# A change to a kernel

A Trainium2 kernel in raw Bass. Each change is traced through the code before it is run; then its result is given, and at the end why.

## The inputs

From the reference program:

~~~python
kernel_name = 'mk_perceiver_d2_seqx_r8_75a08e'
~~~

The reference program's inputs, by name, type and shape:

~~~text
x: float32 [8, 32, 256]
ctx_2048: float32 [8, 512, 256]
mask_BxS2_bk0: bool [8, 512]
L0_xattn_ln_w: float32 [256]
L0_xattn_ln_b: float32 [256]
L0_xattn_wq: float32 [2048, 256]
L0_xattn_wq_scale: float32 []
L0_xattn_q_in_scale: float32 [256]
L0_xattn_wqx: float32 [2048, 256]
L0_xattn_wqx_scale: float32 []
L0_xattn_qx_in_scale: float32 [256]
L0_xattn_wk: float32 [1024, 256]
L0_xattn_wk_scale: float32 []
L0_xattn_k_in_scale: float32 [256]
L0_xattn_wv: float32 [1024, 256]
L0_xattn_wv_scale: float32 []
L0_xattn_v_in_scale: float32 [256]
L0_xattn_w_kv_x: float32 [2048, 256]
L0_xattn_qln_w: float32 [128]
L0_xattn_qln_b: float32 [128]
L0_xattn_kln_w: float32 [128]
L0_xattn_kln_b: float32 [128]
L0_xattn_qxln_w: float32 [128]
L0_xattn_qxln_b: float32 [128]
L0_xattn_kxln_w: float32 [128]
L0_xattn_kxln_b: float32 [128]
L0_xattn_wproj: float32 [256, 4096]
L0_xattn_proj_w_scale: float32 []
L0_xattn_proj_in_scale: float32 []
L0_xattn_proj_smooth: float32 [4096]
L0_attn_Wxproj: float32 [129, 256]
L0_attn_Winproj: float32 [64, 256]
L0_attn_Woutproj: float32 [256, 64]
L0_attn_conv_w: float32 [256, 1, 4]
L0_attn_conv_b: float32 [256]
L0_attn_A_log: float32 [64]
L0_attn_D: float32 [256]
L0_ffn_Wr: float32 [256, 8]
L0_ffn_Wg: float32 [8, 256, 256]
L0_ffn_Wu: float32 [8, 256, 256]
L0_ffn_Wd: float32 [8, 256, 256]
L1_attn_Wq: float32 [256, 256]
L1_attn_Wk: float32 [256, 64]
L1_attn_Wv: float32 [256, 64]
L1_attn_Wo: float32 [256, 256]
L1_ffn_lut: float32 [16]
L1_ffn_gate_idx: int32 [688, 256]
L1_ffn_up_idx: int32 [688, 256]
L1_ffn_down_idx: int32 [256, 688]
~~~

## The kernel

This version passes the check below. Parts that the changes do not touch are left out, as marked.

~~~python
from contextlib import ExitStack
import concourse.bass as bass
from concourse import mybir
fp32 = mybir.dt.float32
fp32r = mybir.dt.float32r
bf16 = mybir.dt.bfloat16
u16 = mybir.dt.uint16
u8 = mybir.dt.uint8
i32 = mybir.dt.int32
ALU = mybir.AluOpType
ACT = mybir.ActivationFunctionType
AX = mybir.AxisListType.X
DS = bass.DynSlice
B, S, C, NK = 8, 32, 256, 512
T = B * S
TT, CT, KT = T // 128, C // 128, NK // 128
G, HPG, D = 8, 2, 128
NH = G * HPG
NCH = 6
VARIANT = [0, 0, 1, 3, 3, 2]
# ... lines 21 to 27 stand in the diff
LUTN = 16
NLUT = 3 * CT * IPAD
FP8_MAX = 448.0
# ... lines 31 to 39 left out
NVEC = _n
CONST, _n = {}, 0
for _name, _w in [("ident", 128), ("ones", 128), ("center", 128), ("cos", T), ("sin", T), ("iota", LUTN)]:
    CONST[_name] = slice(_n, _n + _w)
    _n += _w
# ... lines 45 to 51 stand in the diff
    ("ctx_hi0", CT * NK, FRONT, LOOP), ("beta", NH * T, FRONT, LOOP), ("qtmp", 2560, FRONT, LOOP),
    ("wch", 2 * CT * 1024, FRONT, FRONT), ("raw", 2 * TT * 1024, FRONT, FRONT), ("lnT", CT * T, FRONT, FRONT),
    ("xs", 4 * CT * T, FRONT, FRONT), ("zlnT", 8 * T, FRONT, FRONT), ("uT", 8 * T, FRONT, FRONT),
# ... lines 55 to 61 stand in the diff
    ("ssm", 3400, TAIL, TAIL), ("gateup", 2 * 2 * CT * C, TAIL, TAIL), ("down", NE * CT * C, TAIL, TAIL),
    ("moe", 2 * 2 * CT * T, TAIL, TAIL),
    ("ffn", 2 * IT * T, LATE, LATE), ("rot", 2 * 2 * 512 + 2 * 2 * 128 + 2 * 128 + 4 * C, LATE, LATE),
    ("rotact", 4 * 1024, LATE, LATE), ("probs", 2 * TT * NK, LATE, LATE),
]
def place():
    at, done = {}, []
    for name, words, first, last in WORDS:
# ... lines 70 to 76 left out
        at[name] = spot
# ... lines 78 to 83 left out
RING_AT, RING_OWNER = {}, []
# ... lines 85 to 90 left out
def build(nc, io, out):
    ctx = ExitStack()
    with ctx:
        at, words = place()
        size = {name: w for name, w, _, _ in WORDS}
        size["A"], at["A"] = size["A_first"] + size["A_last"], at["A_first"]
        def tensor(name, dtype):
            with ExitStack() as stack:
                if at[name]:
# ... lines 100 to 106 stand in the diff
            return ctx.enter_context(nc.semaphore(name))
        def buf(name, *dims, skip=0, dtype=fp32):
            n = 1
            for d in dims:
                n *= d
            wide = {fp32: 1, fp32r: 1, i32: 1, bf16: 2, u8: 4}[dtype]
            v = tensors[name, dtype if dtype == fp32r else fp32][:, skip:skip + -(-n // wide)]
            if dtype not in (fp32, fp32r):
                v = v.bitcast(dtype)
            if len(dims) == 2:
                return v.rearrange("p (a b) -> p a b", a=dims[0])
            if len(dims) == 3:
                return v.rearrange("p (a b c) -> p a b c", a=dims[0], b=dims[1])
            return v
        def bank(n, *dims):
            v = PS[:, n * 512:(n + 1) * 512]
            if len(dims) == 2:
                return v[:, 0:dims[0] * dims[1]].rearrange("p (a b) -> p a b", a=dims[0])
            if len(dims) == 3:
                return v[:, 0:dims[0] * dims[1] * dims[2]].rearrange("p (a b c) -> p a b c", a=dims[0], b=dims[1])
            return v
        consts, vec = buf("consts", NCONST), buf("vec", NVEC)
# ... lines 129 to 132 left out
        ident, ones = const("ident"), const("ones")
        _at = [0]
        def small(*dims):
            n = 1
            for d in dims:
                n *= d
            v = buf("small", *dims, skip=_at[0])
            _at[0] += n
            return v
        st, mv = small(NH, 6), small(NH, 2)
# ... lines 143 to 151 stand in the diff
        logit, eq, cand = small(TT, NE), small(TT, NE), small(TT, NE)
        oh = [small(TT, NE), small(TT, NE)]
        top, best, gate2, prob = small(2, TT), small(2, TT), small(2, TT), small(2, TT)
# ... lines 155 to 161 stand in the diff
        ld_const, ld_x, ld_wkn, ld_wkT, ld_wvT = (sem(n) for n in ("ld_const", "ld_x", "ld_wkn", "ld_wkT", "ld_wvT"))
        ld_chunk = [sem("ld_chunk0"), sem("ld_chunk1")]
        ld_wpc, ld_wpx = sem("ld_wpc"), sem("ld_wpx")
        ld_idx = [sem("ld_idx0"), sem("ld_idx1"), sem("ld_idx2")]
        dve_step, act_step, pool_step = sem("dve_step"), sem("act_step"), sem("pool_step")
        ln_var, ln_rstd, ln_done = sem("ln_var"), sem("ln_rstd"), sem("ln_done")
        low_full, low_read = sem("low_full"), {"act": sem("low_read_act"), "dve": sem("low_read_dve")}
        u_ready = sem("u_ready")
        rounded, catc_odd = sem("rounded"), sem("catc_odd")
        wpx_hi_ready, wpx_split = sem("wpx_hi_ready"), sem("wpx_split")
        wk_hi_ready, wk_split, wpc_hi_ready, wpc_split = (sem(n) for n in ("wk_hi_ready", "wk_split", "wpc_hi_ready",
                                                                           "wpc_split"))
        ctx_hi_ready, ctx_split, A_hi_ready, A_split = (sem(n) for n in ("ctx_hi_ready", "ctx_split", "A_hi_ready",
                                                                         "A_split"))
        pbd_zero, z_act, deviations, y_core = (sem(n) for n in ("pbd_zero", "z_act", "deviations", "y_core"))
        xs_ready, wk_centered, bk_ready = sem("xs_ready"), sem("wk_centered"), sem("bk_ready")
        proj_full, proj_read = sem("proj_full"), sem("proj_read")
        z_ready = sem("z_ready")
        ring_full = sem("ring_full")
        ring_read = {"act": sem("ring_read_act"), "dve": sem("ring_read_dve")}
        shifted_core, exp_core, pbd_ready, catc_even = (sem(n) for n in ("shifted_core", "exp_core", "pbd_ready",
# ... lines 183 to 189 stand in the diff
            "shifted", "p_ready", "psum_ready", "sum_full", "r_ready", "pctx", "px_ready"))
        v_full, v_read, catx_ready, proj_out = (sem(n) for n in ("v_full", "v_read", "catx_ready", "proj_out"))
        idx_ready, lut_term = sem("idx_ready"), sem("lut_term")
        lut_added = [sem("lut_added0"), sem("lut_added1"), sem("lut_added2")]
        class Steps:
# ... lines 195 to 200 left out
            def loop(self, i, first, per):
                self.start, self.per, self.first = self.base + self.k, per, first
                self.base, self.k = (i - first) * per + self.start, 0
# ... lines 204 to 206 left out
        def newton(dve, step, r, r0, v, t):
            step(nc.vector.tensor_tensor(t, r0, r0, ALU.mult))
            step(nc.vector.scalar_tensor_tensor(t, t, -0.5, v, ALU.mult, ALU.mult))
            step(nc.vector.scalar_tensor_tensor(r, t, 1.5, r0, ALU.add, ALU.mult))
# ... lines 211 to 221 left out
        def act_rstd(act, step, n, k, src=None, scale=1.0):
# ... lines 223 to 247 left out
        wkc = buf("wkc", G, C)
        wkT, wvT = buf("wkT", CT, G * D), buf("wvT", CT, G * D)
        wch = [buf("wch", CT, 1024), buf("wch", CT, 1024, skip=2048)]
# ... lines 251 to 253 left out
        lnT, xs = buf("lnT", CT, T), buf("xs", 4, CT, T)
        zlnT, uT, kT, v = buf("zlnT", 8, T), buf("uT", 8, T), buf("kT", G, T), buf("v", TT, 1024)
# ... lines 256 to 261 left out
        catc = buf("catc", NH, T)
        assert at["A_last"] == at["A_first"] + NH * C
        A = buf("A", B, CT, NH * S)
        beta = buf("beta", NH, T)
        ctxT = [buf("ctxT_ring", CT, NK), buf("ctxT_ring", CT, NK, skip=CT * NK)]
        keysr = [buf("ctx_ring", KT, C), buf("ctx_ring", KT, C, skip=KT * C)]
        sS = [buf("s", KT, NK), buf("s", KT, NK, skip=KT * NK)]
        sq = buf("sq", 1024, dtype=bf16)
        mx, nm, R = buf("vecs", 512), buf("vecs", 512, skip=512), buf("vecs", 512, skip=1536)
        diag = buf("vecs", 4, 128, skip=1024)
        ps2 = buf("vecs", 2, 512, skip=2048)
        px = buf("px", CT, NH, 64)
        catx = buf("catx", NH, T, dtype=fp32r)
        idx = buf("idx", 3, CT * IPAD, dtype=u8)
        lutt = buf("luttmp", 3, CT * IPAD)
# ... lines 277 to 283 stand in the diff
        A_hi = buf("qtmp", CT, NK, skip=1280, dtype=fp32r)
        A_lo = buf("A", B, CT, NH * S, dtype=fp32r)
        wpc_hi = [buf("kT", 8, C, dtype=fp32r), buf("xs", 8, C, dtype=fp32r)]
# ... lines 287 to 319 stand in the diff
                    nc.tensor.matmul(o, x_hi, hi[:, c, :], start=c == 0, stop=False)
                    nc.tensor.matmul(o, x_hi, lo[:, c, :], start=False, stop=False)
                    last = nc.tensor.matmul(o, x_lo, hi[:, c, :], start=False, stop=c == CT - 1)
                return last
# ... lines 324 to 330 stand in the diff
            def spread(b):
# ... lines 332 to 349 stand in the diff
                    if j == 0 and i % 4 == 0:
                        pe.wait_ge(wpx_split, i // 4 + 1)
                    cat = catx[:, i, j * 128:j * 128 + 128]
                    nc.tensor.matmul(bank(j)[:, 0:C], cat, wpx_hi[:, i, :], start=i == 0, stop=False)
                    last = nc.tensor.matmul(bank(j)[:, 0:C], cat, wpx_lo[:, i, :], start=False, stop=i == NH - 1)
# ... lines 355 to 382 stand in the diff
            project_out(1, range(8, NH), 8)
        def loop_act(act, self_step):
            def split_A(b):
                if not (isinstance(b, int) and b == 0):
                    act.wait_ge(st_full, 4 * b)
                if isinstance(b, int):
                    part = A[:, b, :, :]
                else:
                    part = A[:, DS(b, 1), :, :].rearrange("p o c m -> p (o c) m")
                    nc.scalar.activation(nt[:, 27:28], ones[:, 0:1], ACT.Copy)
                nc.scalar.activation(A_hi, part, ACT.Copy).then_inc(A_hi_ready, 1)
# ... lines 394 to 456 stand in the diff
            for q in which:
                m = q % 3
                jc, jl = CONST["iota"].start + q // 3, COL["lut"].start + q // 3
                first = isinstance(e0, int) and e0 + q // 3 == 0
                if first:
                    nc.vector.wait_ge(idx_ready, m + 1)
                elif not (isinstance(e0, int) and e0 + q // 3 == 1):
                    nc.vector.wait_ge(lut_added[m], 16 * (e0 + q // 3 - 1))
                nc.vector.tensor_scalar(lutw[:, m, :] if first else lutt[:, m, :], idx[:, m, :], consts[:, DS(e0 + jc, 1)],
                                        vec[:, DS(e0 + jl, 1)], ALU.is_equal, ALU.mult).then_inc(lut_term, 1)
        def add(pool, e0, which):
            for q in which:
# ... lines 469 to 520 stand in the diff
                    part, lo = A[:, b, :, :], A_lo[:, b, :, :]
                else:
                    part, lo = (v[:, DS(b, 1), :, :].rearrange("p o c m -> p (o c) m") for v in (A, A_lo))
                nc.vector.tensor_tensor(lo, part, A_hi, ALU.subtract).then_inc(A_split, 1)
            def lo_of_context(b, k):
                dve.wait_ge(ctx_hi_ready, b + 1)
                nc.vector.tensor_tensor(ctx_lo[k], ctxT[k], ctx_hi[k], ALU.subtract).then_inc(ctx_split, 1)
            def sums(b, k):
                dve.wait_ge(p_ready, b + 1)
                if not (isinstance(b, int) and b == 0):
# ... lines 531 to 554 stand in the diff
                if k == 0 and not (isinstance(b, int) and b == 0):
                    dve.wait_ge(v_full, b)
                for c in range(CT):
                    nc.vector.tensor_tensor(px[:, c, :, k * S:(k + 1) * S], bank(5 + c, NH, S),
# ... lines 559 to 565 stand in the diff
            def quantize_values(p, hf):
                heads = slice(8 * hf, 8 * hf + 8)
                dve.wait_ge(v_read, 2 * p + hf + 2)
                self_step(nc.vector.tensor_scalar(y_q, y_q, FP8_MAX, -FP8_MAX, ALU.min, ALU.max))
                dst = catx[:, heads, DS(2 * S * p, 2 * S)]
                self_step(nc.vector.tensor_scalar(e_q.bitcast(u16), y_q.bitcast(u16), 0x7F80,
                                                  None, ALU.bitwise_and))
                self_step(nc.vector.tensor_scalar(m_q, e_q, FP8_MIN_NORMAL, ROUND, ALU.max,
                                                  ALU.mult))
                self_step(nc.vector.tensor_tensor(t_q, y_q, m_q, ALU.add))
                nc.vector.tensor_tensor(dst, t_q.rearrange("p (a q) -> p a q", a=8),
                                        m_q.rearrange("p (a q) -> p a q", a=8), ALU.subtract)\
                    .then_inc(catx_ready, 1)
# ... lines 579 to 612 stand in the diff
                                                   bank(5 + c, NH, S)[:, 8 * hf:8 * hf + 8, :],
                                                   R[:, m].rearrange("p (a q) -> p a q", a=8), ALU.mult)
                last.then_inc(px_ready, 1)
            for hf in range(2):
                read_values(3, hf)
                quantize_values(3, hf)
                if hf == 0:
                    dve.wait_ge(proj_out, 1)
# ... lines 621 to 881 left out
        def turn_heads(copy, quadrants, done):
            for b4 in quadrants:
                src = bank(4 + b4, TT, 4, S)
# ... lines 885 to 888 left out
        def tail_act(act, step):
# ... lines 890 to 917 left out
            for j in range(TT):
                act.wait_ge(sc_shift, j + 1)
                nc.scalar.activation(pr[:, j, :], pr[:, j, :], ACT.Exp, bias=amax[:, j:j + 1],
                                     accum_out=asum[:, j:j + 1]).then_inc(sc_exp, 1)
                act.wait_ge(pt_full, j + 1)
                nc.scalar.activation(pT[:, j, :], bank(2 + j), ACT.Copy).then_inc(pt_ready, 1)
            act_rstd(act, step, TT, 10)
            act.wait_ge(qkv_full, 6)
            nc.scalar.activation(vr, bank(5, TT, 128), ACT.Copy).then_inc(v_ready, 1)
            for half in range(2):
                act.wait_ge(rsc_shift, half + 1)
                r = rs_[:, 16 * half:16 * half + 16, :]
                nc.scalar.activation(r, r, ACT.Exp, scale=0.25).then_inc(rsc_exp, 1)
# ... lines 931 to 937 left out
        def tail_pool(pool, step):
            pool.wait_ge(loop_over, 3)
            nc.gpsimd.memset(hpad[:, :, :, 0:3], 0.0).then_inc(hpad_zero, 1)
            for c in range(CT):
                last = nc.gpsimd.tensor_tensor(diagD[:, c, :], ident, col("ssm_d", c).broadcast_to([128, 128]), ALU.mult)
            last.then_inc(diag_d, 1)
# ... lines 944 to 949 stand in the diff
                token_norm(dve, step, x, h, 6 + k).then_inc(ln_done, 1)
                dve.wait_ge(turned, k)
            dve.wait_ge(proj_out, 2)
# ... lines 953 to 1006 left out
            nc.vector.tensor_tensor(gate2[:, 1, :], top[:, 1, :], top[:, 0, :], ALU.subtract).then_inc(gap_ready, 1)
# ... lines 1008 to 1022 left out
            def add_expert(e, k):
                dve.wait_ge(down_full, e + 1)
                dve.wait_ge(moe_added, e + 1)
                o = bank(4 + k, TT, C)
                for j in range(TT):
                    last = nc.vector.scalar_tensor_tensor(x[:, j, :], o[:, j, :],
                                                          mixw.rearrange("p j e -> p (j e)")[:, DS(e + j * NE, 1)],
# ... lines 1030 to 1036 stand in the diff
            with dve.Fori(1, 4) as i:
# ... lines 1038 to 1045 stand in the diff
            nc.vector.memset(nt[:, 29:30], 0.0).then_inc(x_ready, 1)
            norm(3)
            nc.vector.tensor_copy(hT, bank(6, CT, T)).then_inc(hT_ready, 1)
            for j in range(TT):
                dve.wait_ge(sc_full, j + 1)
                step(nc.vector.scalar_tensor_tensor(pr[:, j, :], bank(j), C ** -0.5, negm[:, j, :], ALU.mult, ALU.add))
                nc.vector.tensor_reduce(amax[:, j:j + 1], pr[:, j, :], AX, ALU.max, negate=True).then_inc(sc_shift, 1)
# ... lines 1053 to 1071 left out
            for half in range(2):
                dve.wait_ge(rsc_full, half + 1)
                m = slice(16 * half, 16 * half + 16)
                src = PS[:, 1024 * half:1024 * half + 1024].rearrange("p (g q) -> p g q", g=2)[:, :, 0:256]
                step(nc.vector.transpose(rs_[:, m, :].rearrange("p (g a) q -> p g (a q)", g=2), src))
                step(nc.vector.tensor_reduce(amax[:, m], rs_[:, m, :], AX, ALU.max))
                nc.vector.tensor_tensor(rs_[:, m, :], rs_[:, m, :], amax[:, m].unsqueeze(2).broadcast_to([128, 16, 32]),
                                        ALU.subtract).then_inc(rsc_shift, 1)
# ... lines 1080 to 1103 left out
        def _(sp):
            sp.dma_start(x, io["x"]).then_inc(ld_x, 16)
            sp.dma_start(vec, io["vectors"]).then_inc(ld_const, 16)
            sp.dma_start(consts, io["consts"]).then_inc(ld_const, 16)
            sp.dma_start(wch[0], io["chunks"][0]).then_inc(ld_chunk[0], 16)
            sp.dma_start(wkn, io["wk_nat"]).then_inc(ld_wkn, 16)
            sp.dma_start(wch[1], io["chunks"][1]).then_inc(ld_chunk[1], 16)
            sp.dma_start(wkT, io["wkT"]).then_inc(ld_wkT, 16)
            for n in range(2, NCH):
                sp.wait_ge(proj_full, 4 * (n - 1))
                sp.dma_start(wch[n % 2], io["chunks"][n]).then_inc(ld_chunk[n % 2], 16)
                if n == 3:
                    for b in range(2):
                        sp.dma_start(ctxT[b], io["ctxT"][b]).then_inc(ld_ctxT[b], 16)
                        sp.dma_start(keysr[b], io["ctx"][b]).then_inc(ld_ctx[b], 16)
# ... lines 1119 to 1124 left out
            def load_ctxT(b, k):
                sp.wait_ge(st_full, 4 * b - 4)
                sp.dma_start(ctxT[k], io["ctxT"][DS(b, 1)].rearrange("o p c n -> (o p) c n")).then_inc(ld_ctxT[k], 16)
            def load_ctx(b, k):
# ... lines 1129 to 1140 stand in the diff
            tail_sync(sp)
        @block.tensor
        def _(pe):
# ... lines 1144 to 1156 left out
            def project(n):
                pe.wait_ge(xs_ready, SCALED.index(VARIANT[n]) + 1)
                pe.wait_ge(ld_chunk[n % 2], 16 * (n // 2 + 1))
                for q in range(4):
                    j, hf = q // 2, q % 2
# ... lines 1162 to 1194 left out
            def scores(n):
                low = n == 4
                if low:
                    pe.wait_ge(low_read["act"], 4)
                else:
                    pe.wait_ge(ring_read["act"], reads("act", RING_AT["turn3"] + 4))
                for i in range(4):
                    o = bank(i if low else ring("scores3", i), TT, 256)
                    for j in range(TT):
                        last = nc.tensor.matmul(o[:, j, :], kT[:, 4 * low + i, j * 128:j * 128 + 128],
                                                zq[low][:, 2 * i:2 * i + 2, j * 128:j * 128 + 128],
                                                start=True, stop=True)
                    last.then_inc(low_full if low else ring_full, 1)
            def mix(n):
                low = n == 4
                pe.wait_ge(pbd_ready, n - 2)
                pe.wait_ge(proj_read, 24)
                for i in range(4):
                    g = 4 * low + i
                    o = bank(i if low else ring("mix3", i), HPG, T)
                    for j in range(TT):
                        last = nc.tensor.matmul(o[:, :, j * 128:j * 128 + 128], v[:, j, g * D:(g + 1) * D],
                                                pbd[low][:, 2 * i + j, :, :], start=True, stop=True)
                    last.then_inc(low_full if low else ring_full, 1)
# ... lines 1219 to 1254 left out
        def _(act):
# ... lines 1256 to 1263 left out
            def read_chunk(n):
                for q in range(4):
                    j, hf = q // 2, q % 2
# ... lines 1267 to 1276 left out
                    nc.scalar.activation(dst[:, j, hf * 512:hf * 512 + 512], bank(q), ACT.Copy,
                                         scale=col("w_scale", VARIANT[n])).then_inc(proj_read, 1)
# ... lines 1279 to 1523 left out
def kernel(**inputs):
# ... lines 1525 to 1533 left out
    X, M = "L0_xattn_", "L0_attn_"
# ... lines 1535 to 1552 left out
    consts = np.ascontiguousarray(np.concatenate([
        np.eye(128), np.ones((128, 128)), np.eye(128) - 1.0 / D, cos, sin,
        np.broadcast_to(np.arange(LUTN)[None, :], (128, LUTN))], 1).astype(f32))
# ... lines 1556 to 1578 left out
        "consts": consts, "vectors": vectors, "x": tiles(a["x"].reshape(T, C)),
        "wk_nat": wkv[:1024].reshape(G, D, C).transpose(1, 0, 2).reshape(128, G * C),
        "chunks": np.stack([tiles(w.T) for w in chunks]),
        "wkT": tiles(wkv[:1024].T), "wvT": tiles(wkv[1024:].T), "wproj": tiles(a[X + "wproj"].T),
# ... lines 1583 to 1602 left out
~~~

## The check

Each version is built for the chip and then run in the instruction-level simulator with its race detector on. The run must end, and the outputs must be finite and agree with the reference within bounds. A version can fail by a data race, a semaphore race, a deadlock, NaN or inf, wrong values, a read of memory that it has not written, or a refusal by the build. The simulator fills memory that was never written with NaN and refuses most reads of bytes that still belong to an earlier tile.

## Change 1, to the kernel above

~~~diff
--- before.py
+++ after.py
@@ -21,7 +21,7 @@
 SCALED = [0, 1, 3, 2]
 EPS = 1e-5
 SSM = 64
-TURN = 2 * (16 + 3 + 3) + 8
+TURN = 2 * (3 + 2 + 2 + 1 + 1) + 8
 NE = 8
 INTER, IPAD = 688, 768
 IT = IPAD // 128
@@ -45,7 +45,7 @@
 NCONST = _n
 FRONT, LOOP, TAIL, LATE = range(4)
 WORDS = [
-    ("consts", NCONST, FRONT, LATE), ("vec", NVEC, FRONT, LATE), ("small", 1008, FRONT, LATE),
+    ("consts", NCONST, FRONT, LATE), ("vec", NVEC, FRONT, LATE), ("small", 1200, FRONT, LATE),
     ("x", TT * C, FRONT, LATE), ("core", TT * C, FRONT, LATE), ("A_first", NH * C, FRONT, TAIL),
     ("A_last", NH * C, FRONT, LOOP), ("ctxT_ring", 2 * CT * NK, FRONT, LOOP), ("ctx_ring", 2 * KT * C, FRONT, LOOP),
     ("wkT", CT * G * D, FRONT, LOOP), ("wvT", CT * G * D, FRONT, LOOP), ("wkc", G * C, FRONT, LOOP),
@@ -55,7 +55,7 @@
     ("kT", G * T, FRONT, FRONT), ("v", TT * 1024, FRONT, FRONT), ("attn", 1024, FRONT, FRONT),
     ("catc", NH * T, FRONT, FRONT),
     ("s", 2 * KT * NK, LOOP, LOOP), ("sq", 512, LOOP, LOOP), ("vecs", 6 * NK, LOOP, LOOP),
-    ("px", CT * NH * 64, LOOP, LOOP), ("ctx_hi1", CT * NK, LOOP, LOOP), ("catx", NH * T, LOOP, TAIL),
+    ("px", CT * NH * 64, LOOP, LOOP), ("betaT", 4 * T, LOOP, LOOP), ("ctx_hi1", CT * NK, LOOP, LOOP), ("catx", NH * T, LOOP, TAIL),
     ("luttmp", 3 * CT * IPAD, LOOP, TAIL), ("lutw", NLUT, LOOP, LATE), ("idx", NLUT // 4, LOOP, LATE),
     ("keysT", CT * B * NK, TAIL, LATE), ("keys", B * KT * C, TAIL, LATE), ("mask", 2 * TT * NK, TAIL, LATE),
     ("h", TT * C, TAIL, LATE), ("hT", CT * T, TAIL, LATE), ("maskraw", TT * NK // 4, TAIL, TAIL),
@@ -100,7 +100,7 @@
                     stack.enter_context(nc.sbuf_tensor(f"below_{name}_{dtype}", [128, at[name]], fp32))
                 return stack.enter_context(nc.sbuf_tensor(f"{name}_{dtype}", [128, size[name]], dtype))
         tensors = {(name, fp32): tensor(name, fp32) for name in size}
-        for name in ("wkc", "wkT", "ctx_hi0", "ctx_hi1", "ctxT_ring", "qtmp", "kT", "xs", "wch", "catc", "A", "catx", "A_first"):
+        for name in ("wkc", "wkT", "ctx_hi0", "ctx_hi1", "ctxT_ring", "qtmp", "kT", "xs", "wch", "catc", "A", "catx", "A_first", "beta"):
             tensors[name, fp32r] = tensor(name, fp32r)
         PS = ctx.enter_context(nc.psum_tensor("PS", [128, 4096], fp32))
         def sem(name):
@@ -143,9 +143,9 @@
         var, rs0, rs, nt = small(32), small(32), small(32), small(32)
         inv_scale, inv_smooth = small(4 * CT), small(2 * NH)
         amax, asum = small(32), small(32)
-        ssq, krs0 = small(2, G), small(2, G)
-        kvar, krs, knt, eps = small(G), small(G), small(G), small(1)
-        mcol = small(4)
+        ssq, krs0, krs = small(2, KT, G), small(KT, G), small(2, KT, G)
+        kvar, knt, eps = small(KT, G), small(KT, G), small(1)
+        mcol, mbeta, mshift = small(4), small(4), small(4)
         pscale = small(1)
         negA = small(1)
         nbias = small(NH)
@@ -155,7 +155,7 @@
         mixw, mixt = small(TT, NE), small(TT, NE)
         iota8, wide = small(TT, NE), small(128)
         attends = small(TT)
-        assert _at[0] <= 1008, _at
+        assert _at[0] <= 1200, _at
         x = buf("x", TT, C)
         core = buf("core", TT, C)
         h, hT = buf("h", TT, C), buf("hT", CT, T)
@@ -183,7 +183,8 @@
                                                                          "catc_even"))
         front_over, loop_over = sem("front_over"), sem("loop_over")
         ld_ctxT, ld_ctx = [sem("ld_ctxT0"), sem("ld_ctxT1")], [sem("ld_ctx0"), sem("ld_ctx1")]
-        kx_full, sq_ready, krstd_ready = (sem(n) for n in ("kx_full", "sq_ready", "krstd_ready"))
+        kx_full, sq_ready, krstd_ready, krs_ready, beta_turned = (sem(n) for n in ("kx_full", "sq_ready", "krstd_ready",
+                                                                                   "krs_ready", "beta_turned"))
         st_full, scaled, sum_read, mxf_ready, tr_full, m_ready, diag_ready, mb_full = (sem(n) for n in (
             "st_full", "scaled", "sum_read", "mxf_ready", "tr_full", "m_ready", "diag_ready", "mb_full"))
         shifted, p_ready, psum_ready, sum_full, r_ready, pctx, px_ready = (sem(n) for n in (
@@ -277,7 +278,8 @@
         idx_raw = buf("luttmp", 3, CT * IPAD, dtype=i32)
         lutw = buf("lutw", 3, CT * IPAD)
         wpx = buf("A_first", NH, C)
-        wpx_lo, wpx_hi = buf("A_first", NH, C, dtype=fp32r), buf("A", NH, C, skip=NH * C, dtype=fp32r)
+        wpx_lo, wpx_hi = buf("A_first", NH, C, dtype=fp32r), buf("beta", NH, C, dtype=fp32r)
+        betaT = buf("betaT", 4, T)
         wk_hi, wk_lo = buf("wkc", CT, G * D, dtype=fp32r), buf("wkT", CT, G * D, dtype=fp32r)
         ctx_hi = [buf("ctx_hi0", CT, NK, dtype=fp32r), buf("ctx_hi1", CT, NK, dtype=fp32r)]
         ctx_lo = [buf("ctxT_ring", CT, NK, skip=k * CT * NK, dtype=fp32r) for k in range(2)]
@@ -287,33 +289,44 @@
         wpc_lo, catc_r = buf("wch", NH, C, dtype=fp32r), buf("catc", NH, T, dtype=fp32r)
         SCALE = D ** -0.5
         def loop_pe(pe):
-            def step(b, k, pair=None, prev=True):
+            def step(b, k, pair=None, prev=True, more=True):
+                scores(b, k)
+                if prev:
+                    mix(b - 1, 1 - k, 0)
+                maxima(b)
+                if prev:
+                    mix(b - 1, 1 - k, 1)
+                    total(b - 1)
+                spread(b)
+                if pair is not None:
+                    values(pair, 0)
+                    values(pair, 1)
+                if more:
+                    keys(b + 1, 1 - k)
+            def scores(b, k):
+                pe.wait_ge(ctx_split, b + 1)
+                pe.wait_ge(A_split, b + 1)
+                if not (isinstance(b, int) and b < 2):
+                    pe.wait_ge(sum_read, b - 1)
+                for t in range(KT):
+                    n = 4 * b + t
+                    if t == 1 and k == 0 and not (isinstance(b, int) and b == 0):
+                        pe.wait_ge(v_read, b - 1)
+                    if not (isinstance(b, int) and n < 2):
+                        pe.wait_ge(scaled, n - 1)
+                    lo = A_lo[:, b, :, :] if isinstance(b, int) else A_lo[:, DS(b, 1), :, :].rearrange(
+                        "p o c m -> p (o c) m")
+                    product(bank(2 + t % 2), k, t, A_hi, lo).then_inc(st_full, 1)
+            def keys(b, k):
                 pe.wait_ge(ctx_split, b + 1)
                 for t in range(KT):
                     n = 4 * b + t
                     for hf in range(2):
-                        if not (prev is False and t == 0):
+                        if not (isinstance(b, int) and n == 0):
                             pe.wait_ge(sq_ready, 2 * n + hf - 1)
                         last = product(bank(hf), k, t, wk_hi[:, :, hf * 512:hf * 512 + 512],
                                        wk_lo[:, :, hf * 512:hf * 512 + 512])
                         last.then_inc(kx_full, 1)
-                    if not (prev is False and t < 2):
-                        pe.wait_ge(scaled, n - 1)
-                    if t == 0:
-                        pe.wait_ge(A_split, b + 1)
-                    lo = A_lo[:, b, :, :] if isinstance(b, int) else A_lo[:, DS(b, 1), :, :].rearrange(
-                        "p o c m -> p (o c) m")
-                    product(bank(2 + t % 2), k, t, A_hi, lo).then_inc(st_full, 1)
-                    if prev and t == 0:
-                        maxima(b - 1)
-                        if pair is not None:
-                            values(pair, 0)
-                    if prev and t == 1:
-                        spread(b - 1)
-                    if pair is not None and t == 2:
-                        values(pair, 1)
-                if prev:
-                    mix(b - 1, 1 - k)
             def product(o, k, t, hi, lo):
                 for c in range(CT):
                     x_hi, x_lo = (v[k][:, c, t * 128:t * 128 + 128] for v in (ctx_hi, ctx_lo))
@@ -324,7 +337,7 @@
             def maxima(b):
                 pe.wait_ge(mxf_ready, b + 1)
                 if not (isinstance(b, int) and b == 0):
-                    pe.wait_ge(sum_read, b)
+                    pe.wait_ge(shifted, b)
                 for j in range(4):
                     last = nc.tensor.transpose(bank(4, 4, 128)[:, j, :], mx[:, j * 128:j * 128 + 128], ident)
                 last.then_inc(tr_full, 1)
@@ -332,18 +345,20 @@
                 pe.wait_ge(diag_ready, b + 1)
                 nc.tensor.matmul(bank(4), ones, diag.rearrange("p a q -> p (a q)"), start=True,
                                  stop=True).then_inc(mb_full, 1)
-            def mix(b, k):
-                pe.wait_ge(p_ready, b + 1)
-                pe.wait_ge(ld_ctx[k], 8 * (b - k) + 16)
-                if not (isinstance(b, int) and b == 0):
-                    pe.wait_ge(px_ready, 2 * b)
-                for c in range(CT):
-                    for t in range(KT):
-                        last = nc.tensor.matmul(bank(5 + c), keysr[k][:, t, c * 128:c * 128 + 128], sS[k][:, t, :],
-                                                start=t == 0, stop=t == KT - 1)
-                    last.then_inc(pctx, 1)
+            def mix(b, k, c):
+                if c == 0:
+                    pe.wait_ge(p_ready, b + 1)
+                    pe.wait_ge(ld_ctx[k], 8 * (b - k) + 16)
+                    if not (isinstance(b, int) and b == 0):
+                        pe.wait_ge(px_ready, 2 * b)
+                for t in range(KT):
+                    last = nc.tensor.matmul(bank(5 + c), keysr[k][:, t, c * 128:c * 128 + 128], sS[k][:, t, :],
+                                            start=t == 0, stop=t == KT - 1)
+                last.then_inc(pctx, 1)
+            def total(b):
                 pe.wait_ge(psum_ready, b + 1)
-                nc.tensor.matmul(bank(4), ones, ps2[:, 0, :], start=True, stop=True).then_inc(sum_full, 1)
+                pe.wait_ge(scaled, 4 * KT * 2 - 1 if isinstance(b, int) and b == B - 1 else 4 * b + 7)
+                nc.tensor.matmul(bank(2), ones, ps2[:, 0, :], start=True, stop=True).then_inc(sum_full, 1)
             def project_out(j, heads, after):
                 pe.wait_ge(catx_ready, after)
                 for i in heads:
@@ -355,28 +370,35 @@
                 if i == NH - 1:
                     last.then_inc(proj_out, 1)
             def values(p, hf):
-                if isinstance(p, int):
+                if isinstance(p, int) and p == 3:
                     pe.wait_ge(px_ready, 4 * p + 3 + hf)
                 elif hf == 0:
                     pe.wait_ge(px_ready, 4 * p + 4)
-                pe.wait_ge(v_read, 2 * p + hf + 1)
+                if hf == 0:
+                    pe.wait_ge(v_read, 2 * p + 1)
+                else:
+                    pe.wait_ge(scaled, 4 * B if isinstance(p, int) and p == 3 else 8 * p + 16)
                 for g in range(4 * hf, 4 * hf + 4):
                     for c in range(CT):
-                        last = nc.tensor.matmul(bank(7)[:, (g % 4) * 128:(g % 4 + 1) * 128],
+                        last = nc.tensor.matmul(bank(3 if hf else 7)[:, (g % 4) * 128:(g % 4 + 1) * 128],
                                                 wvT[:, c, g * D:(g + 1) * D], px[:, c, 2 * g:2 * g + 2, :],
                                                 start=c == 0, stop=c == CT - 1)
                 last.then_inc(v_full, 1)
             pe.wait_ge(wk_split, 1)
             pe.wait_ge(ld_wvT, 16)
+            keys(0, 0)
             step(0, 0, prev=False)
             step(1, 1)
-            with pe.Fori(1, 4) as i:
+            with pe.Fori(1, 3) as i:
                 step(2 * i, 0)
                 step(2 * i + 1, 1, pair=i - 1)
-            maxima(7)
-            spread(7)
-            mix(7, 1)
+            step(6, 0)
+            step(7, 1, pair=2, more=False)
+            pe.wait_ge(sq_ready, 8 * B)
             project_out(0, range(NH), 4)
+            mix(7, 1, 0)
+            total(7)
+            mix(7, 1, 1)
             values(3, 0)
             values(3, 1)
             project_out(1, range(8), 7)
@@ -394,63 +416,71 @@
             def split_context(b, k):
                 act.wait_ge(ld_ctxT[k], 8 * (b - k) + 16)
                 nc.scalar.activation(ctx_hi[k], ctxT[k], ACT.Copy).then_inc(ctx_hi_ready, 1)
-            def step(b, k, prev=True, more=True):
-                for t in range(KT):
-                    n = 4 * b + t
-                    k2 = t % 2
-                    if not (prev is False and t < 2):
-                        act.wait_ge(scaled, n - 1)
-                    for hf in range(2):
-                        act.wait_ge(kx_full, 2 * n + hf + 1)
-                        if not (prev is False and t == 0):
-                            act.wait_ge(sq_ready, 2 * n + hf - 1)
-                        for g in range(4):
-                            last = nc.scalar.activation(sq[:, (4 * hf + g) * D:(4 * hf + g + 1) * D], bank(hf)[:, g * D:(g + 1) * D], ACT.Square,
-                                                        accum_out=ssq[:, k2, 4 * hf + g:4 * hf + g + 1])
-                        last.then_inc(sq_ready, 1)
-                        if prev and t == 1 and hf == 0:
-                            spread_rows(b - 1)
-                    act.wait_ge(sq_ready, 2 * n + 2)
-                    self_step(nc.scalar.activation(krs0[:, k2, :], ssq[:, k2, :], ACT.Ln, scale=1.0 / D, bias=eps))
-                    nc.scalar.activation(krs0[:, k2, :], krs0[:, k2, :], ACT.Exp, scale=-0.5)\
-                        .then_inc(krstd_ready, 1)
-                    if prev and t == 2:
-                        exponentials(b - 1, 1 - k)
-                    if more and t == 1:
-                        split_context(b + 1, 1 - k)
+            def squares(b, k, t):
+                n = 4 * b + t
+                if t == 0 and not (isinstance(b, int) and b < 2):
+                    act.wait_ge(krs_ready, b - 1)
+                for hf in range(2):
+                    act.wait_ge(kx_full, 2 * n + hf + 1)
+                    if not (isinstance(b, int) and n == 0):
+                        act.wait_ge(sq_ready, 2 * n + hf - 1)
+                    for g in range(4):
+                        last = nc.scalar.activation(sq[:, (4 * hf + g) * D:(4 * hf + g + 1) * D],
+                                                    bank(hf)[:, g * D:(g + 1) * D], ACT.Square,
+                                                    accum_out=ssq[:, k, t, 4 * hf + g:4 * hf + g + 1])
+                    last.then_inc(sq_ready, 1)
+            def key_rstd(b, k):
+                act.wait_ge(sq_ready, 8 * b + 8)
+                if not (isinstance(b, int) and b == 0):
+                    act.wait_ge(krs_ready, b)
+                self_step(nc.scalar.activation(krs0, ssq[:, k], ACT.Ln, scale=1.0 / D, bias=eps))
+                nc.scalar.activation(krs0, krs0, ACT.Exp, scale=-0.5).then_inc(krstd_ready, 1)
+            def step(b, k, prev=True, more=True, next_context=True):
                 if more:
                     split_A(b + 1)
+                spread_rows(b)
                 if prev:
                     inverse(b - 1)
+                if next_context:
+                    split_context(b + 2, k)
+                if more:
+                    squares(b + 1, 1 - k, 0)
+                exponentials(b, k)
+                if more:
+                    for t in range(1, KT):
+                        squares(b + 1, 1 - k, t)
+                    key_rstd(b + 1, 1 - k)
             def spread_rows(b):
                 act.wait_ge(m_ready, b + 1)
                 for j in range(4):
-                    last = nc.scalar.activation(diag[:, j, :], ident, ACT.Copy, scale=mcol[:, j:j + 1])
+                    last = nc.scalar.activation(diag[:, j, :], ident, ACT.Copy, scale=mshift[:, j:j + 1])
                 last.then_inc(diag_ready, 1)
             def exponentials(b, k):
                 act.wait_ge(shifted, b + 1)
                 nc.scalar.activation(sS[k], sS[k], ACT.Exp, scale=SCALE).then_inc(p_ready, 1)
             def inverse(b):
                 act.wait_ge(sum_full, b + 1)
-                self_step(nc.scalar.activation(R, bank(4), ACT.Ln))
+                self_step(nc.scalar.activation(R, bank(2), ACT.Ln))
                 nc.scalar.activation(R, R, ACT.Exp, scale=-1.0).then_inc(r_ready, 1)
             split_A(0)
+            split_context(1, 1)
+            for t in range(KT):
+                squares(0, 0, t)
+            key_rstd(0, 0)
             step(0, 0, prev=False)
             step(1, 1)
             with act.Fori(1, 3) as i:
-                self_step.loop(i, 1, 10)
+                self_step.loop(i, 1, 4)
                 step(2 * i, 0)
                 step(2 * i + 1, 1)
                 self_step.over(2)
-            step(6, 0)
-            step(7, 1, more=False)
+            step(6, 0, next_context=False)
             act.wait_ge(ld_wpx, 16)
-            act.wait_ge(st_full, 4 * B)
+            act.wait_ge(beta_turned, 1)
             for i in range(4):
                 nc.scalar.activation(wpx_hi[:, 4 * i:4 * i + 4, :], wpx[:, 4 * i:4 * i + 4, :], ACT.Copy)\
                     .then_inc(wpx_hi_ready, 1)
-            spread_rows(7)
-            exponentials(7, 1)
+            step(7, 1, more=False, next_context=False)
             inverse(7)
             nc.scalar.activation(nt[:, 31:32], nt[:, 0:1], ACT.Copy).then_inc(loop_over, 1)
         def terms(e0, which):
@@ -469,52 +499,59 @@
                 m = q % 3
                 pool.wait_ge(lut_term, 3 * e0 + q + 1)
                 pool.dma_start(lutw[:, m, :], lutt[:, m, :], accum_op=ALU.add).then_inc(lut_added[m], 16)
+        LUT_LOOP = 36
         def loop_pool(pool, self_step):
             for m in range(3):
                 pool.wait_ge(ld_idx[m], 16)
                 nc.gpsimd.tensor_copy(idx[:, m, :], idx_raw[:, m, :]).then_inc(idx_ready, 1)
-            add(pool, 0, range(3, 3 * LUTN))
+            add(pool, 0, range(3, LUT_LOOP))
             self_step(nc.gpsimd.memset(nt[:, 30:31], 0.0))
             nc.gpsimd.memset(nt[:, 30:31], 0.0).then_inc(loop_over, 1)
         def loop_dve(dve, self_step):
-            def step(b, k, pair=None, prev=True, more=True):
+            def step(b, k, entry=0, first=(), then=(), last=(), pair=None, prev=True, more=True, next_context=True):
                 for t in range(KT):
                     n = 4 * b + t
-                    dve.wait_ge(sq_ready, 2 * n + 2)
-                    self_step(nc.vector.tensor_scalar(kvar, ssq[:, t % 2, :], 1.0 / D, EPS, ALU.mult, ALU.add))
-                    dve.wait_ge(krstd_ready, n + 1)
-                    newton(dve, self_step, krs, krs0[:, t % 2, :], kvar, knt)
                     dve.wait_ge(st_full, n + 1)
-                    if t == 0 and prev and not (isinstance(b, int) and b < 2):
+                    if t == 0 and not (isinstance(b, int) and b < 2):
                         dve.wait_ge(pctx, 2 * b - 2)
                     nc.vector.tensor_tensor(sS[k][:, t, :].rearrange("p (g q) -> p g q", g=G), bank(2 + t % 2, G, 64),
-                                            krs.unsqueeze(2).broadcast_to([128, G, 64]), ALU.mult)\
+                                            krs[:, k, t, :].unsqueeze(2).broadcast_to([128, G, 64]), ALU.mult)\
                         .then_inc(scaled, 1)
-                    if prev and t == 0:
-                        maxima(b - 1)
                     if t > 0:
                         dve.wait_ge(scaled, n + 1)
-                        self_step(nc.vector.tensor_tensor(mx, sS[k][:, 0, :] if t == 1 else mx, sS[k][:, t, :], ALU.max))
-                    if t == 3:
-                        nc.vector.tensor_tensor(mx, mx, beta[:, :, DS(b * S, S)], ALU.add).then_inc(mxf_ready, 1)
-                    if pair is not None and t == 1:
-                        read_values(pair, 0)
-                    if prev and t == 1:
-                        shift(b - 1, 1 - k)
-                    if pair is not None and t == 3:
-                        read_values(pair, 1)
-                    if more and t == 2:
-                        lo_of_context(b + 1, 1 - k)
-                    if more and t == 3:
-                        lo_of_A(b + 1)
-                    if prev and t == 3:
-                        sums(b - 1, 1 - k)
-                    if pair is not None and t in (1, 3):
-                        quantize_values(pair, t // 2)
-                    if prev:
-                        table_terms(b, k, t)
+                        top = nc.vector.tensor_tensor(mx, sS[k][:, 0, :] if t == 1 else mx, sS[k][:, t, :], ALU.max)
+                        if t < KT - 1:
+                            self_step(top)
+                        else:
+                            top.then_inc(mxf_ready, 1)
+                if more:
+                    lo_of_A(b + 1)
+                terms(entry, first)
+                maxima(b)
+                terms(entry, then)
+                shift(b, k)
                 if prev:
                     normalise(b - 1, 1 - k)
+                if pair is not None:
+                    read_values(pair, 0)
+                    quantize_values(pair, 0)
+                if next_context:
+                    lo_of_context(b + 2, k)
+                terms(entry, last)
+                if pair is not None:
+                    read_values(pair, 1)
+                    quantize_values(pair, 1)
+                sums(b, k)
+                if more:
+                    key_scale(b + 1, 1 - k)
+            def key_scale(b, k):
+                dve.wait_ge(sq_ready, 8 * b + 8)
+                self_step(nc.vector.tensor_scalar(kvar, ssq[:, k], 1.0 / D, EPS, ALU.mult, ALU.add))
+                dve.wait_ge(krstd_ready, b + 1)
+                self_step(nc.vector.tensor_tensor(knt, krs0, krs0, ALU.mult))
+                self_step(nc.vector.scalar_tensor_tensor(knt, knt, -0.5, kvar, ALU.mult, ALU.mult))
+                nc.vector.scalar_tensor_tensor(krs[:, k], knt, 1.5, krs0, ALU.add, ALU.mult).then_inc(krs_ready, 1)
+                dve.wait_ge(krs_ready, b + 1)
             def lo_of_A(b):
                 dve.wait_ge(A_hi_ready, b + 1)
                 if isinstance(b, int):
@@ -531,24 +568,19 @@
                     dve.wait_ge(sum_full, b)
                 self_step(nc.vector.tensor_tensor(ps2, sS[k][:, 0:2, :], sS[k][:, 2:4, :], ALU.add))
                 nc.vector.tensor_tensor(ps2[:, 0, :], ps2[:, 0, :], ps2[:, 1, :], ALU.add).then_inc(psum_ready, 1)
-            def table_terms(b, k, at):
-                if isinstance(b, int) and b == 1:
-                    if at in (2, 3):
-                        terms(0, range(3 * at - 6, 3 * at - 3))
-                else:
-                    terms(turn_entry, range(6 * k + (0, 1, 2, 4)[at], 6 * k + (1, 2, 4, 6)[at]))
             def maxima(b):
                 dve.wait_ge(tr_full, b + 1)
-                nc.vector.tensor_reduce(mcol, bank(4, 4, 128), AX, ALU.max).then_inc(m_ready, 1)
+                self_step(nc.vector.tensor_reduce(mcol, bank(4, 4, 128), AX, ALU.max))
+                offset = betaT[:, :, DS(b * S, 1)].rearrange("p j o -> p (j o)")
+                self_step(nc.vector.tensor_tensor(mbeta, mcol, offset, ALU.add))
+                nc.vector.tensor_tensor(mshift, mbeta, offset, ALU.subtract).then_inc(m_ready, 1)
             def shift(b, k):
                 dve.wait_ge(mb_full, b + 1)
-                self_step(nc.vector.tensor_tensor(nm.rearrange("p (a q) -> p a q", a=NH), bank(4, NH, S),
-                                                  beta[:, :, DS(b * S, S)], ALU.subtract))
-                nc.vector.tensor_tensor(sS[k], sS[k], nm.unsqueeze(1).broadcast_to([128, KT, 512]), ALU.subtract)\
+                nc.vector.tensor_tensor(sS[k], sS[k], bank(4).unsqueeze(1).broadcast_to([128, KT, 512]), ALU.subtract)\
                     .then_inc(shifted, 1)
             def normalise(b, k):
                 dve.wait_ge(r_ready, b + 1)
-                nc.vector.scalar_tensor_tensor(nm, bank(4), -1.0, R, ALU.mult, ALU.mult).then_inc(sum_read, 1)
+                nc.vector.scalar_tensor_tensor(nm, bank(2), -1.0, R, ALU.mult, ALU.mult).then_inc(sum_read, 1)
                 dve.wait_ge(sum_read, b + 1)
                 self_step(nc.vector.scalar_tensor_tensor(R, nm, 2.0, R, ALU.add, ALU.mult))
                 dve.wait_ge(pctx, 2 * b + 2)
@@ -559,7 +591,7 @@
                                             R.rearrange("p (a q) -> p a q", a=NH), ALU.mult).then_inc(px_ready, 1)
             def read_values(p, hf):
                 dve.wait_ge(v_full, 2 * p + hf + 1)
-                src = bank(7, 8, 64)
+                src = bank(3 if hf else 7, 8, 64)
                 y = y_q.rearrange("p (a q) -> p a q", a=8)
                 nc.vector.tensor_tensor(y, src, inv_smooth[:, NH + 8 * hf:NH + 8 * hf + 8].unsqueeze(2)
                                         .broadcast_to([128, 8, 64]), ALU.mult).then_inc(v_read, 1)
@@ -579,34 +611,36 @@
             dve.wait_ge(front_over, 4)
             nc.vector.memset(nt[:, 29:30], 0.0).then_inc(v_read, 1)
             lo_of_A(0)
+            for q in range(4):
+                quadrant = slice(32 * q, 32 * q + 32)
+                turned_beta = nc.vector.transpose(betaT[quadrant], beta.rearrange("p (j q) t -> p q j t", q=4)[quadrant, q])
+            turned_beta.then_inc(beta_turned, 1)
+            dve.wait_ge(beta_turned, 1)
+            lo_of_context(1, 1)
+            key_scale(0, 0)
             step(0, 0, prev=False)
-            step(1, 1)
+            step(1, 1, 0, (), range(3), range(3, 6))
             with dve.Fori(1, 3) as i:
                 self_step.loop(i, 1, TURN)
-                turn_entry = 4 * i - 2
-                step(2 * i, 0)
-                step(2 * i + 1, 1, pair=i - 1)
+                step(2 * i, 0, 4 * i - 2, (0,), (1, 2), (3, 4, 5, 6))
+                step(2 * i + 1, 1, 4 * i - 2, (7,), (8, 9), (10, 11), pair=i - 1)
                 self_step.over(2)
-            turn_entry = 10
-            step(6, 0)
-            step(7, 1, pair=2, more=False)
+            step(6, 0, 10, (0,), (1, 2), (3, 4, 5), next_context=False)
+            def split_weights(parts):
+                for i in parts:
+                    dve.wait_ge(wpx_hi_ready, i + 1)
+                    nc.vector.tensor_tensor(wpx_lo[:, 4 * i:4 * i + 4, :], wpx[:, 4 * i:4 * i + 4, :],
+                                            wpx_hi[:, 4 * i:4 * i + 4, :], ALU.subtract).then_inc(wpx_split, 1)
+            step(7, 1, pair=2, more=False, next_context=False)
+            split_weights(range(4))
             self_step(nc.vector.tensor_tensor(pscale, col("proj_w_scale"), col("proj_in_scale"), ALU.mult))
             self_step(nc.vector.scalar_tensor_tensor(x, core, pscale, x, ALU.mult, ALU.add))
-            maxima(7)
-            shift(7, 1)
-            for i in range(4):
-                dve.wait_ge(wpx_hi_ready, i + 1)
-                nc.vector.tensor_tensor(wpx_lo[:, 4 * i:4 * i + 4, :], wpx[:, 4 * i:4 * i + 4, :],
-                                        wpx_hi[:, 4 * i:4 * i + 4, :], ALU.subtract).then_inc(wpx_split, 1)
-                if i == 1:
-                    sums(7, 1)
-            terms(14, range(6))
             dve.wait_ge(r_ready, 8)
             dve.wait_ge(pctx, 16)
             dve.wait_ge(v_full, 6)
             for hf in range(2):
                 m = slice(256 * hf, 256 * hf + 256)
-                self_step(nc.vector.scalar_tensor_tensor(nm[:, m], bank(4)[:, m], -1.0, R[:, m], ALU.mult, ALU.mult))
+                self_step(nc.vector.scalar_tensor_tensor(nm[:, m], bank(2)[:, m], -1.0, R[:, m], ALU.mult, ALU.mult))
                 self_step(nc.vector.scalar_tensor_tensor(R[:, m], nm[:, m], 2.0, R[:, m], ALU.add, ALU.mult))
                 for c in range(CT):
                     last = nc.vector.tensor_tensor(px[:, c, 8 * hf:8 * hf + 8, S:2 * S],
@@ -944,6 +978,7 @@
             pool.wait_ge(ld_w["mask"], 16 * B)
             step(nc.gpsimd.tensor_copy(mask, mask_u8))
             nc.gpsimd.tensor_scalar(negm, mask, -1.0, 1e30, ALU.add, ALU.mult).then_inc(mask_ready, 1)
+            add(pool, 0, range(LUT_LOOP, 3 * LUTN))
         def tail_dve(dve, step):
             def norm(k):
                 dve.wait_ge(x_ready, k)
@@ -1030,7 +1065,9 @@
                                                           x[:, j, :], ALU.mult, ALU.add)
                 last.then_inc(moe_added, 1)
             activate(0, 0)
+            terms(12, (0, 1))
             activate(1, 1)
+            terms(12, (2,))
             dve.wait_ge(mask_ready, 1)
             step(nc.vector.tensor_reduce(attends, mask, AX, ALU.max))
             add_expert(0, 0)
@@ -1038,8 +1075,10 @@
                 step.loop(i, 1, 2)
                 activate(2 * i, 0)
                 add_expert(2 * i - 1, 1)
+                terms(i + 12, (0, 1))
                 activate(2 * i + 1, 1)
                 add_expert(2 * i, 0)
+                terms(i + 12, (2,))
                 step.over(3)
             add_expert(7, 1)
             dve.wait_ge(moe_added, 9)
@@ -1129,12 +1168,12 @@
                 sp.wait_ge(pctx, 2 * b - 2)
                 sp.dma_start(keysr[k], io["ctx"][DS(b, 1)].rearrange("o p c n -> (o p) c n")).then_inc(ld_ctx[k], 16)
             load_ctxT(2, 0)
+            load_ctxT(3, 1)
             with sp.Fori(1, 3) as i:
-                load_ctxT(2 * i + 1, 1)
                 load_ctx(2 * i, 0)
                 load_ctxT(2 * i + 2, 0)
                 load_ctx(2 * i + 1, 1)
-            load_ctxT(7, 1)
+                load_ctxT(2 * i + 3, 1)
             sp.dma_start(wpx, io["wproj"][:, NH:2 * NH, :]).then_inc(ld_wpx, 16)
             load_ctx(6, 0)
             load_ctx(7, 1)
~~~

### Trace

1. Hunks, in order.
- `TURN` drops from 52 to 26.
- `small` grows from 1008 to 1200 words. `betaT` (1024 words, LOOP) is new. `beta` gets an fp32r view.
- `ssq`, `krs0`, `krs`, `kvar`, `knt` become per batch. `mbeta`, `mshift` are new.
- Semaphores `krs_ready`, `beta_turned` are new.
- `wpx_hi` moves from `A` to `beta`.
- PE loop: `keys(b+1)` runs after `scores(b)`, `mix` is split, sums go to bank 2, odd value halves to bank 3.
- ACT loop: `squares`, `key_rstd`, new order.
- DVE loop: `key_scale`, `maxima` with `betaT`, new order.
- LUT entries 12 to 15 move to the tail.
- SP: the ctxT(odd) loads move.

2. Space. Old private statistics: 16+16+8+8+8+1+4 = 61. New: 64+32+64+32+32+1+12 = 237. Growth is 176, under the 192 added. SBUF growth is 192+1024 = 1216 words, 4864 bytes. The printed LOOP entries come to 55488 words plus `NVEC`, against 57344 active words (224 KiB). The old ones were 54272, already past 208 KiB, so this build is not held to 208. `NVEC` is hidden, and fewer than 1856 words would fit. No refusal is shown.

3. Self counts. DVE per step: 2 running maxima, 2 in `maxima`, 1 in `normalise`, 1 in `sums`, 3 in `key_scale`, so 9. Twice 9, plus 8 for two quantizations, is 26. ACT: `key_rstd` 1 and `inverse` 1, over two steps 4, matching `loop(i, 1, 4)`.

4. Banks 0 and 1. `keys` waits `sq_ready >= 2n+hf-1`; at n=1, hf=0 that is 1, the read of n=0, hf=0. `project_out(0)` writes bank 0 after `sq_ready >= 64`, the last square. Ordered.

5. Bank 2. Does `total(b)` overwrite unread scores? It waits `scaled >= 4b+7`; for b=0 that is 7, batch 1's t=2, the last use of bank 2. For b=7, 31 is t=2 of batch 7. The next scores wait `sum_read >= b-1`: scores(2) waits 1, given by normalise(0), which follows ACT's read through `r_ready`. total(7) follows `mix(7,1,0)`, which waits `px_ready >= 14`, after normalise(6). Closed.

6. Bank 3. `values(p,1)` with p=0 in step 3 waits `scaled >= 16`, all of batch 3. scores(4) at t=1 waits `v_read >= 3`: one seed plus two reads. values(3,0) waits `v_read >= 7`, covering the read of values(2,1) before values(3,1) writes. Closed.

7. Bank 4. The transposes of batch b wait `shifted >= b`, and the broadcast follows `diag_ready`, itself after `m_ready`. The final DVE code reads bank 2, where the sum now is.

8. Circular waits, middle step b=3 (i=1). PE: scores(3), mix(2,0) needs p_ready 3; maxima(3); mix(2,1); total(2) needs psum_ready 3, given at the end of DVE step 2. spread(3) needs ACT `spread_rows(3)`, whose only prior wait is split_A(4) on st_full 16. DVE normalise(2) waits r_ready 3 and v_full 2; values(0) on PE needs px_ready 4, from step 2, and scaled 16. Then keys(4) needs ctx_split 5, from DVE step 2. ACT squares(4) then exponentials(3) lead to sums(3). No cycle.

9. SP order. ctxT(3) waits st_full 8, ctx(2) waits pctx 2, ctxT(4) waits 12, ctx(3) waits pctx 4, ctxT(5) waits 16. ACT's `split_context(b+2)` wants them in that order. The last, ctxT(7), waits 24; ACT wants it in step 5, whose scores give 24. keys(b) precede scores(b) on PE, and matmuls complete in order, so st_full also covers the keys' reads of the ring.

10. Statistics. squares(2,t=0) waits krs_ready 1, key_scale(0)'s read of `ssq[0]`. key_rstd(b) waits krs_ready b before rewriting `krs0`. `krs` is read after `krs_ready >= b+1`. `mshift` is rewritten only after shift, which follows mb_full and diag_ready.

11. `betaT`. Column j*128+p of `mx` is head 4j+p//32, token p%32. The blockwise transpose gives betaT[32q+p, j, 32b+c] = beta[32q+c, 4j+q, 32b+p]. With c=0 and beta equal on all partitions, this is the right offset. The shift is constant over keys either way: `mshift` is near the maximum, and normalising removes it. 32-partition slices and 32×32 blocks suit the DVE, as the Trainium skill's account of its transpose states.

12. `wpx_hi` over `beta`: 16·256 words fit 4096. ACT waits `beta_turned`, signalled on the last transpose of an in-order engine, and no later code reads `beta`. `wpx` lands in A_first after st_full 24, past batches 0 to 3. `beta` is LOOP memory, so tail buffers may lie on it; DVE's tail opens with `dve.wait_ge(proj_out, 2)`, while the waits of SP and of the mask load are left out.

13. LUT. The loop terms are entries 0,1; 2 to 5; 6 to 9; 10,11: 36 terms for `LUT_LOOP`. The tail gives 12 and, for i=1..3, 13 to 15. terms(12) waits 16·11, met by eleven loop adds per m. terms(13) waits 16·12; Pool reaches that add after the mask work, which waits for none of these terms. `luttmp` lives through TAIL. By first fit, the LATE buffers would find room below it.

14. New early writes. ACT's `split_context(1, 1)` writes `ctx_hi1` without the earlier kx_full wait, and `betaT` is written straight after `front_over >= 4`. Both may overlie FRONT buffers such as `xs` or `zlnT`. Formerly kx_full 4 stood behind A_split, hence behind front_over. Whether ACT waits for front_over in its caller, and which engines give the four increments, are left out. This is an open risk, not a shown race.

15. Finish. project_out(0) waits wpx_split; DVE splits after sums(7), whose p_ready 8 comes from ACT without PE's projection. mix(7), total(7), px_ready 15 and 16 and values(3) follow. No cycle.

16. Weighing: every printed chain closes. The riskiest printed access is bank 3 shared by scores and values, closed by `pe.wait_ge(v_read, b - 1)` and the `scaled` wait. What remains is hidden ordering at the front and tail, where a data race would be the likeliest failure. The forecast is a pass.

Verdict before the run: it passes the check (chance of passing: 70 in 100).

### Result

The version failed with a data race.

~~~text
RaceCondition: Single-core race (core 0)
WRITE(mask_dt.float32) without proper synchronization with prior op READ(beta_dt.float32r) which is PE instruction #1050, but this WRITE is only synchronized with PE instructions through #1041.
Prior Instruction I-1496 :  PE Matmult out=[dt.float32@PS_set+512:[[4096, 128], [1, 256]]] in=[dt.float32r@beta_dt.float32r_set+1024:[[4096, 128], [1, 256]], dt.float32r@catx_dt.float32r_set+1152:[[4096, 128], [1, 128]]] start_tensor_calc=False stop_tensor_calc=False tile_size=(128, 128) tile_position=(0, 0) 
Current Instruction I-2886 :  PL TensorCopy wait:S[ld_mask]>=128 out=[dt.float32@mask_dt.float32_set:[[2048, 128], [1, 1024]]] in=[dt.uint8@maskraw_dt.float32_set:[[1024, 128], [1, 1024]]]  update:S[pool_step]++1
~~~

## Trying a fix

The message sets Pool's write of `mask` against PE #1050, a read of `beta` at +1024; the write is ordered only behind PE through #1041. Bank 1, `catx` at +1152 and `beta` at +1024 give i=4, j=1: the ninth matmul of `project_out(1, range(8), 7)`. So #1041 ends `values(3, 1)`. The line that moved `wpx_hi` to `beta` set it off. `beta` ends with LOOP, and first fit puts the TAIL buffer `mask` at `beta`+1024. Pool waits `loop_over` 3 and `ld_mask` 128, neither of which covers the last projection. The copy has to wait for `proj_out` 2, given by its last matmul. DVE's tail has that wait already. Placing it at the copy keeps the new home and leaves Pool's earlier tail work free.

~~~diff
--- before.py
+++ after.py
@@ -977,4 +977,5 @@
             last.then_inc(diag_d, 1)
             pool.wait_ge(ld_w["mask"], 16 * B)
+            pool.wait_ge(proj_out, 2)
             step(nc.gpsimd.tensor_copy(mask, mask_u8))
             nc.gpsimd.tensor_scalar(negm, mask, -1.0, 1e30, ALU.add, ALU.mult).then_inc(mask_ready, 1)
~~~

`proj_out` reaches 2 only after every read of `wpx_hi`, so `mask` and the following `negm` are ordered. PE's projection needs nothing that Pool gives after this wait, so no cycle appears; no count or space changes. By first fit the last batch of `keys` covers `beta` words 0 to 1023, and its loads and their waits are left out. A second race there is the main risk, along with the moved table entries. Chance of passing: 70 in 100.

The patched version passed the check.

The pass confirms that `pool.wait_ge(proj_out, 2)` cures the reported race; the patched version was not run on a chip. It gives up any overlap of the mask copy and `negm` with the last projection. "first fit puts the TAIL buffer `mask` at `beta`+1024" and the forecast's place for `keys` guess at the left-out `place`; the message shows only that the accesses overlap. No race on `keys` was reported.

## Why change 1 failed

The architecture page of the Trainium skill gives the rule: engines run independently, and only a semaphore orders them. Before the change PE read the high weights from A's second half; the last printed read of `beta` was DVE's in `shift(7, 1)`. A chip lacks the order too: an early copy would put mask values into the projection weights. Not run on a chip.

The trace in hindsight. The trace's forecast was wrong, and step 12 went wrong. It said that "tail buffers may lie on it", then cited `dve.wait_ge(proj_out, 2)`, which guards DVE's writes only, and set the mask load aside as left out.

The load writes `maskraw`. The write that mattered was printed in the diff's context: `step(nc.gpsimd.tensor_copy(mask, mask_u8))`. Step 13 even passed through "the mask work", but only for LUT counts. Pairing the LOOP end of `beta` with the `project_out` reads and Pool's tail write would have raised the fault. Step 16 repeated the error: its "every printed chain closes" is false, since no printed wait joins PE's last reads of `wpx_hi` to that write, and it named bank 3 as the riskiest printed access.

Step 14's front concern stands unchanged in the patched version, and the race detector did not report it there. Step 13's remark on first fit was a guess, as `place` is mostly left out. The word sums of step 2 and the counts of step 3 recount correctly.

To carry over. When a buffer moves into another's bytes, compare its last read on every engine with the lifetime of its new host. Then, for each engine that writes or loads a later tenant, find a wait before its first such write that covers the last read, directly or through a chain of semaphores.
